# A change to a kernel

A Trainium2 kernel in raw Bass. Each change is traced through the code before it is run; then its result is given, and at the end why.

## The inputs

From the reference program:

~~~python
kernel_name = 'mk_xattn_seq_d2_seqx_r4_15ef7e'
~~~

The reference program's inputs, by name, type and shape:

~~~text
x: float32 [2, 512, 512]
ctx_2048: float32 [2, 1024, 512]
mask_Bx1xSxS2_ff0: float32 [2, 1, 512, 1024]
L0_xattn_Wq: float32 [512, 512]
L0_xattn_bq: float32 [512]
L0_xattn_Wk: float32 [512, 128]
L0_xattn_bk: float32 [128]
L0_xattn_Wv: float32 [512, 128]
L0_xattn_bv: float32 [128]
L0_xattn_Wo: float32 [512, 512]
L0_xattn_bo: float32 [512]
L0_xattn_gamma: float32 [512]
L0_xattn_beta: float32 [512]
L1_xattn_ln1_scale: float32 [512]
L1_xattn_ln1_offset: float32 [512]
L1_xattn_wq1: float32 [512, 2048]
L1_xattn_bq1: float32 [2048]
L1_xattn_wk1: float32 [512, 2048]
L1_xattn_bk1: float32 [2048]
L1_xattn_wv1: float32 [512, 2048]
L1_xattn_bv1: float32 [2048]
L1_xattn_wo1: float32 [2048, 512]
L1_xattn_bo1: float32 [512]
L1_xattn_bias_k1: float32 [1, 1, 16, 128]
L1_xattn_bias_v1: float32 [1, 1, 16, 128]
L1_xattn_ln2_scale: float32 [512]
L1_xattn_ln2_offset: float32 [512]
L1_xattn_wq2: float32 [512, 2048]
L1_xattn_bq2: float32 [2048]
L1_xattn_wk2: float32 [512, 2048]
L1_xattn_bk2: float32 [2048]
L1_xattn_wv2: float32 [512, 2048]
L1_xattn_bv2: float32 [2048]
L1_xattn_wo2: float32 [2048, 512]
L1_xattn_bo2: float32 [512]
L1_xattn_bias_k2: float32 [1, 1, 16, 128]
L1_xattn_bias_v2: float32 [1, 1, 16, 128]
L1_xattn_ln_mlp_scale: float32 [512]
L1_xattn_ln_mlp_offset: float32 [512]
L1_xattn_w_fc1: float32 [512, 2048]
L1_xattn_b_fc1: float32 [2048]
L1_xattn_w_fc2: float32 [2048, 512]
L1_xattn_b_fc2: float32 [512]
~~~

## The kernel

This version passes the check below. Parts that the changes do not touch are left out, as marked.

~~~python
from contextlib import ExitStack
import numpy as np
import concourse.bass as bass
from concourse import mybir
F32 = mybir.dt.float32
F32R = mybir.dt.float32r
BF16 = mybir.dt.bfloat16
F16 = mybir.dt.float16
ALU = mybir.AluOpType
ACT = mybir.ActivationFunctionType
AX = mybir.AxisListType
P = 128
B, L, S, D = 2, 512, 1024, 512
CT, LT, ST = D // P, L // P, S // P
KVH, GROUPS, HD = 8, 4, 16
NH0 = KVH * GROUPS
LAYERS, HEADS, KD = 2, 16, 128
PAIRS = HEADS // 2
F = 2048
FPAIRS = F // 256
# ... lines 21 to 40 stand in the diff
U_END = [u + (PAIRS - 1) * U_PAIR for u in U_LOOP]
U_B = U_END[-1] + 12 + U_MLP
F_Q0, F_K0, F_Q1, F_K1, F_V = 0, (1, 2), 3, (4, 5), (6, 7, 8, 9)
FS_K0, FS_K1, FS_V, FS_Q0, FS_Q1 = (0, 1), (2, 3), (4, 5, 6, 9), 7, 8
F_PAIR = 10
QK_B = 2 + LAYERS * PAIRS + FPAIRS // 2
# ... lines 47 to 51 left out
def build(nc, d):
    with ExitStack() as ctx:
        sems = {}
        def sem(name):
            sems[name] = ctx.enter_context(nc.semaphore(name))
            return sems[name]
        start = (nc.sbuf_base + 31) // 32 * 32
        at = [start]
        def sb(name, shape, dt, n=1):
            size = int(np.prod(shape[1:])) * (2 if dt in (BF16, F16) else 4)
            made = []
            for i in range(n):
                made.append(nc.alloc_sbuf_tensor_at(name if n == 1 else f"{name}{i}", shape, dt, offset=at[0]))
                at[0] += (size + 31) // 32 * 32
            return made[0] if n == 1 else made
        ctxT = sb("ctxT", [P, CT, S], F32R, 2)
        hT = sb("hT", [P, CT, L], F32R, 2)
        x_res = sb("x_res", [P, LT, D], F32)
# ... lines 70 to 72 left out
        stg_o = sb("stg_o", [P, 2, D], F32)
# ... lines 74 to 77 left out
        cols0 = sb("cols0", [P, 5], F32)
# ... lines 79 to 81 left out
        mean_var = sb("mean_var", [P, LT, 2], F32)
        lnv = sb("lnv", [P, 5, LT], F32)
# ... lines 84 to 87 left out
        mask = sb("mask", [P, LT, S], F32)
        loop0 = at[0]
        sm = sb("sm", [P, S], F32, 2)
        p0 = sb("p0", [P, S], F32, 2)
        p16 = [sb(f"p16_{i}", [P, ST, P], F16, 2) for i in range(2)]
        end0 = at[0]
        at[0] = loop0
        w0q = sb("w0q", [P, CT, D], F32R, 2)
        w0kv = sb("w0kv", [P, CT, 256], F32R, 2)
        assert at[0] <= end0
        at[0] = inputs_at = end0
# ... lines 99 to 105 stand in the diff
        ends = [at[0]]
        at[0] = parts_at
        parts = sb("parts", [P, 3, 512], BF16, 2)
        at[0] = inputs_at
        st_ctx = sb("st_ctx", [P, CT, S], F32)
        st_x = sb("st_x", [P, CT, L], F32)
# ... lines 112 to 145 left out
        ps_s = [ctx.enter_context(nc.psum_tensor(f"ps_s{i}", [P, S], F32)) for i in range(2)]
        ps_t = [ctx.enter_context(nc.psum_tensor(f"ps_t{i}", [P, 512], F32)) for i in range(2)]
        ps_m = [ctx.enter_context(nc.psum_tensor(f"ps_m{i}", [P, 512], F32)) for i in range(2)]
        scr_k = nc.dram_tensor("scr_k", [2, P, 3, 512], BF16, kind="Internal").ap()
        scr_q = nc.dram_tensor("scr_q", [4, P, 3, 512], BF16, kind="Internal").ap()
        const_in = sem("const_in")
# ... lines 152 to 158 stand in the diff
        qk_hi, qk_lo = sem("qk_hi"), sem("qk_lo")
        v_hi, v_lo = sem("v_hi"), sem("v_lo")
        o_hi, o_lo = sem("o_hi"), sem("o_lo")
        bank_filled = sem("bank_filled")
# ... lines 163 to 169 stand in the diff
        row_added = sem("row_added")
        var_done, sqrt_done, ln_done = sem("var_done"), sem("sqrt_done"), sem("ln_done")
        turn_filled, h_done, h_hi, h_lo = sem("turn_filled"), sem("h_done"), sem("h_hi"), sem("h_lo")
        col_done = sem("col_done")
        proj_hi, proj_lo = sem("proj_hi"), sem("proj_lo")
        s_filled, raw_done, nm_done, exp_done = sem("s_filled"), sem("raw_done"), sem("nm_done"), sem("exp_done")
        t_filled, t_hi, t_lo = sem("t_filled"), sem("t_hi"), sem("t_lo")
        px_copied, c_hi, c_lo = sem("px_copied"), sem("c_hi"), sem("c_lo")
        den_done = sem("den_done")
        g_hi, g_lo, mlp_out = sem("g_hi"), sem("g_lo"), sem("mlp_out")
        out_ready, batch_done = sem("out_ready"), sem("batch_done")
        apart_sp, apart_pe, apart_dve = sem("apart_sp"), sem("apart_pe"), sem("apart_dve")
        dve_step = sem("dve_step")
# ... lines 183 to 187 left out
        def q_all(h):
            return [x[:] for x in qT[h]]
        def v_tiles(i):
            return [x[:, 2 * i:2 * i + 2, :] for x in v]
# ... lines 192 to 194 left out
        def _(sp):
            for dst, name in ((cols, "cols"), (cols0, "cols0"), (colf, "colf"), (lnc, "lnc"), (bv0, "bv0")):
                src = d[name]
                sp.dma_start(dst[:], src.partition_broadcast(P) if name == "bv0" else src).then_inc(const_in, 16)
            def apart():
                sp.sem_inc(apart_sp, 1)
            def load_row(k, i):
                sp.wait_ge(row_added, k + 1)
                sp.dma_start(row[:], d["rows"][i, :].partition_broadcast(P)).then_inc(row_in, 16)
            def load_qk(use, src):
                sp.wait_ge(qk_lo, 2 * use + 2)
                sp.dma_start(stg_qk[:], src).then_inc(qk_in, 16)
            def load_v(use, src):
                sp.wait_ge(v_lo, use + 1)
                sp.dma_start(stg_v[:], src).then_inc(v_in, 16)
            def load_o(use, src):
                sp.wait_ge(o_lo, use + 1)
                sp.dma_start(stg_o[:], src).then_inc(o_in, 16)
            def load_bv(k, f):
                sp.wait_ge(proj_lo, 2 + F_PAIR * k)
                sp.dma_start(bv_row[:], d["bv"][f, :].partition_broadcast(P)).then_inc(bv_in, 16)
            def inputs(b):
                sp.dma_start(st_kv[:], d["w0kv"]).then_inc(kv_in, 16)
                sp.dma_start(st_ctx[:], d["ctxT"][b, :, :, :]).then_inc(ctx_in, 16)
                sp.dma_start(st_x[:], d["xT"][b, :, :, :]).then_inc(x_in, 16)
                load_qk(b * QK_B, d["w0q"])
            def batch(b, last):
                sp.wait_ge(batch_done, b + 1)
                sp.dma_start(mask[:], d["mask"][b, :, :, :]).then_inc(mask_in, 16)
                sp.dma_start(x_res[:], d["x"][b, :, :, :]).then_inc(xres_in, 16)
                load_row(b * TURNS, 0)
                sp.dma_start(stg_o[:], d["rows0"].partition_broadcast(P)).then_inc(rows0_in, 16)
                load_qk(b * QK_B + 1, d["w0o"])
                for i in range(6):
                    sp.wait_ge(part_done, b * 6 + i + 1)
                    scr = scr_k[i, :, :, :] if i < 2 else scr_q[i - 2, :, :, :]
                    sp.dma_start(scr, parts[i % 2][:]).then_inc(scr_out, 16)
                    sp.wait_ge(scr_out, 16 * (b * 6 + i + 1))
                    apart()
                    for j in range(len(Q_ORDER)):
                        part = (K_ORDER if i < 2 else Q_ORDER)[j]
                        rows_j = slice(HD * j, HD * j + HD)
# ... lines 237 to 243 stand in the diff
                    load_qk(b * QK_B + 3 + f, d["wqk"][f + 1, :, :, :])
                load_qk(b * QK_B + 2, d["wqk"][0, :, :, :])
                for y in range(LAYERS):
                    pair_loads(y * PAIRS)
                    load_row(b * TURNS + 1 + y, y + 1)
                    if y == 0:
                        sp.wait_ge(row_added, b * TURNS + 3)
                        apart()
                    with sp.Fori(0, PAIRS - 1) as pr:
# ... lines 253 to 259 left out
                for j in range(FPAIRS // 2):
                    if j < FPAIRS // 2 - 1:
                        load_qk(b * QK_B + 3 + V_B + j, d["wqk"][V_B + 1 + j, :, :, :])
                    elif not last:
                        sp.wait_ge(h_lo, CT * (b * TURNS + 4))
# ... lines 265 to 267 left out
                for lt in range(LT):
                    sp.wait_ge(out_ready, b * LT + lt + 1)
                    sp.dma_start(d["out"][b, :, lt, :], x_res[:, lt, :]).then_inc(out_done, 16)
                sp.wait_ge(out_done, 16 * LT * (b + 1))
# ... lines 272 to 407 left out
        def _(act):
            def copy(out, in_):
                return nc.scalar.activation(out, in_, ACT.Copy)
            def split_w0(use, w):
                act.wait_ge(qk_in, 16 * (use + 1))
                copy(w[0][:].rearrange("p (s c) n -> p s (c n)", s=2), stg_qk[:]).then_inc(qk_hi, 2)
            def split_qk(use, slot):
                act.wait_ge(qk_in, 16 * (use + 1))
                copy(wa[0][:, slot].rearrange("p c n -> p (c n)"), stg_qk[:, slot, :]).then_inc(qk_hi, 1)
            def split_v(use):
                act.wait_ge(v_in, 16 * (use + 1))
                copy(wa[0][:, 2].rearrange("p c n -> p (c n)"), stg_v[:]).then_inc(v_hi, 1)
            def split_o(use):
                act.wait_ge(o_in, 16 * (use + 1))
                copy(wo[0][:], stg_o[:]).then_inc(o_hi, 1)
            def root(k):
                act.wait_ge(var_done, k + 1)
                nc.scalar.activation(lnv[:, 1, :], lnv[:, 0, :], ACT.Sqrt).then_inc(sqrt_done, 1)
            def turn_hi(k):
                for i, c in enumerate(TURN_ORDER):
                    act.wait_ge(h_done, CT * k + i + 1)
                    copy(hT[0][:, c, :], h_fea[:, c, :]).then_inc(h_hi, 1)
            with act.Fori(0, B) as b:
                act.wait_ge(kv_in, 16 * (b + 1))
                copy(w0kv[0][:], st_kv[:]).then_inc(in_hi, 1)
                act.wait_ge(ctx_in, 16 * (b + 1))
                for c in range(CT):
                    copy(ctxT[0][:, c, :], st_ctx[:, c, :]).then_inc(in_hi, 1)
                act.wait_ge(x_in, 16 * (b + 1))
                copy(hT[0][:], st_x[:]).then_inc(in_hi, 1)
                split_w0(b * QK_B, w0q)
                act.wait_ge(in_lo, (b + 1) * (CT + 1))
                act.wait_ge(kv_lo, b + 1)
# ... lines 441 to 454 stand in the diff
                exp0(0)
                exp0(1)
                with act.Fori(0, KVH - 1) as kv:
                    t0 = (b * KVH + kv) * STEPS0
                    for t in range(STEPS0):
                        step0(t, True)
                t0 = (b * KVH + KVH - 1) * STEPS0
                for t in range(STEPS0):
                    step0(t, t + 2 < STEPS0)
                for i, c in enumerate(TURN_ORDER):
                    act.wait_ge(turn_filled, CT * (b * TURNS) + i + 1)
                    copy(hT[0][:, c, :], turned_bank(c)).then_inc(h_hi, 1)
                for y in range(LAYERS):
                    def hi_proj(n, k, dst):
                        act.wait_ge(bank_free, n0 + n + 3)
                        x = proj[k % 2][:]
                        if len(dst[0].shape) == 3:
                            x = x.rearrange("p (s n) -> p s n", s=2)
                        copy(dst[0], x).then_inc(proj_hi, 1)
                    def exp(t):
                        h, lt, i = t // LT % 2, t % LT, t % STEPS
                        act.wait_ge(nm_done, T + t + 1)
                        nc.scalar.activation(pext[:, i:i + 1], lb[:, h, lt:lt + 1], ACT.Exp,
                                             bias=nm[:, i:i + 1], scale=SCALE1)
                        nc.scalar.activation(p[t % 2][:], ps_s[t % 2][:], ACT.Exp, bias=nm[:, i:i + 1],
                                             scale=SCALE1, accum_out=sums[:, i:i + 1]).then_inc(exp_done, 1)
                    def turned(t):
                        off = (t % 2) * P
                        for q in range(2):
                            act.wait_ge(t_filled, 2 * (T + t) + q + 1)
                            copy(pT[t // 2 % 2][0][:, 4 * q:4 * q + 4, off:off + P],
                                 ps_t[q][:].rearrange("p (s n) -> p s n", s=4)).then_inc(t_hi, 1)
                    def extra_weights(n, j):
                        act.wait_ge(bank_filled, n0 + n + 1)
                        copy(pextb[j % 2][:], ps_m[n % 2][:, 256:512]).then_inc(px_copied, 1)
                    def c_halves(n, j):
                        act.wait_ge(bank_free, n0 + n + 3)
                        h, off = j // 2, (j % 2) * 256
                        copy(cT[0][:, h, off:off + 256], cf[j % 2][:]).then_inc(c_hi, 1)
# ... lines 494 to 497 left out
                    start, vs = (T_START, T_V) if y == 0 else (L_START, L_V)
                    if y == 0:
                        split_qk(b * QK_B + 2, 0)
                        split_qk(b * QK_B + 2, 1)
                        split_v(it)
                        root(b * TURNS)
                        for i in range(2):
                            hi_proj(T_K0[i], FS_K0[i], k_half(0, i))
                        for i in range(2):
                            hi_proj(T_K1[i], FS_K1[i], k_half(1, i))
                    root(b * TURNS + 1 + y)
                    for i in range(2):
# ... lines 510 to 521 stand in the diff
                    turned(1)
                    exp(3)
                    split_qk(b * QK_B + 3 + f0, 1)
                    with act.Fori(0, PAIRS - 1) as pr:
                        it = b * V_B + f0 + pr
                        f = f0 + pr
                        T = it * STEPS
                        n0 = b * U_B + U_LOOP[y] + pr * U_PAIR
                        for t in range(2, STEPS + 2):
                            turned(t)
                            if t == 4:
                                hi_proj(K0[0], F_K0[0], k_half(0, 0))
                            if t == 5:
                                hi_proj(K0[1], F_K0[1], k_half(0, 1))
                            if t == 8:
                                hi_proj(K1[1], F_K1[1], k_half(1, 1))
# ... lines 538 to 591 left out
                def gelu(fp):
                    act.wait_ge(g_lo, (b * FPAIRS + fp) * 2 + 2)
                    for i in range(2):
                        act.wait_ge(bank_filled, b * U_B + U_B - U_MLP + 2 * fp + i + 1)
                        nc.scalar.activation(g[i][:], ps_m[i][:], ACT.Gelu,
                                             bias=colf[:, fp * 2 + i:fp * 2 + i + 1]).then_inc(bank_free, 1)
# ... lines 598 to 614 left out
        def _(pe):
            def passes(out, lhs, rhs, n_tiles, start=True, stop=True):
                for c in range(n_tiles):
                    for i, (x, y) in enumerate(PASSES):
                        mm = nc.tensor.matmul(out, lhs(x, c), rhs(y, c), start=start and c == 0 and i == 0,
                                              stop=stop and c == n_tiles - 1 and i == 2)
                return mm
            def free(n):
                pe.wait_ge(bank_free, n + 1)
            def turn(k, src, ready=None):
                for lt in range(LT):
                    if ready is not None:
                        pe.wait_ge(ln_done, ready + lt + 1)
                    for c in TURN_ORDER:
                        mm = nc.tensor.transpose(turned_bank(c)[:, lt * P:(lt + 1) * P],
                                                 src[:, lt, c * P:(c + 1) * P], ident[:])
                        if lt == LT - 1:
                            mm.then_inc(turn_filled, 1)
            def apart():
                pe.sem_inc(apart_pe, 1)
            pe.wait_ge(const_made, 2)
            pe.sem_inc(pv0_done, 2)
            with pe.Fori(0, B) as b:
                nb = b * U_B
                pe.wait_ge(kv_lo, b + 1)
                pe.wait_ge(in_lo, b * (CT + 1) + CT)
                for i in range(2):
# ... lines 642 to 669 stand in the diff
                                              k_stack[:, bass.ds(head, 1), n * 512:(n + 1) * 512],
                                              start=True, stop=True)
                    mm.then_inc(s0_filled, 1)
                def turned0(t):
                    pe.wait_ge(exp0_done, t0 + t + 1)
                    for q in range(2):
                        pe.wait_ge(t0_lo, 2 * (t0 + t) + q + 1)
                        for s in range(4):
                            st = 4 * q + s
                            mm = nc.tensor.transpose(ps_t[q][:, s * P:(s + 1) * P],
                                                     p0[t % 2][:, st * P:(st + 1) * P], ident[:])
                        mm.then_inc(t0_filled, 1)
                def values0(t):
# ... lines 683 to 685 left out
                    pe.wait_ge(t0_lo, 2 * (t0 + t + 1) + 2)
                    for st in range(ST):
                        for x in range(2):
                            mm = nc.tensor.matmul(ps_m[lt % 2][:, gr * VW:gr * VW + 49], p16[t % 2][x][:, st, :],
                                                  v3[:, st, bass.ds(kv, 1), 0:49],
                                                  start=st == 0 and x == 0, stop=st == ST - 1 and x == 1)
                    mm.then_inc(pv0_done, 1)
                kv, turns0 = 0, b * KVH
                t0 = turns0 * STEPS0
                for t in range(3):
                    scores0(t)
                turned0(0)
                scores0(3)
                with pe.Fori(0, KVH - 1) as kv:
                    turns0 = b * KVH + kv
# ... lines 701 to 706 stand in the diff
                t0 = turns0 * STEPS0
                for t in range(1, STEPS0):
                    turned0(t)
                    if t + 3 < STEPS0:
                        scores0(t + 3)
                    values0(t - 1)
                values0(STEPS0 - 1)
                n0 = nb + U_PROJ0
# ... lines 715 to 717 left out
                pe.wait_ge(qk_lo, 2 * (b * QK_B) + 6)
                for lt in range(LT):
                    free(n0 + T_OUT + lt)
                    passes(ps_m[(T_OUT + lt) % 2][:], lambda x, c: hT[x][:, c, lt * P:(lt + 1) * P],
                           lambda y, c: w0o[y][:, c, :], CT).then_inc(bank_filled, 1)
                for y in range(LAYERS):
                    def project(n, slot, h, src, tokens):
                        free(n0 + n)
                        passes(ps_m[n % 2][:], lambda x, c: wa[x][:, slot, c, h * P:(h + 1) * P],
                               lambda q, c: src[q][:, c, tokens], CT).then_inc(bank_filled, 1)
                    def project_k(n, h, i):
                        project(n, 1, h, ctxT, slice(i * 512, (i + 1) * 512))
                    def project_q(n, h):
                        project(n, 0, h, hT, slice(0, L))
                    def project_v(n, i):
                        free(n0 + n)
                        for s in range(2):
                            st = 2 * i + s
                            mm = passes(ps_m[n % 2][:, s * 256:(s + 1) * 256],
                                        lambda x, c: ctxT[x][:, c, st * P:(st + 1) * P],
                                        lambda q, c: wa[q][:, 2, c, :], CT)
                        mm.then_inc(bank_filled, 1)
                    def projected(k):
                        pe.wait_ge(proj_lo, F0 + k + 3)
                    def extra_logits(n, k, h):
                        free(n0 + n)
                        projected(k)
                        for lt in range(LT):
                            for x in range(2):
                                mm = nc.tensor.matmul(ps_m[n % 2][:, 2 * lt:2 * lt + 2],
# ... lines 748 to 750 left out
                    def scores(t):
                        h, lt = t // LT % 2, t % LT
                        for n in range(2):
                            mm = passes(ps_s[t % 2][:, n * 512:(n + 1) * 512],
# ... lines 755 to 757 left out
                    def turned(t):
                        pe.wait_ge(exp_done, T + t + 1)
                        for q in range(2):
                            pe.wait_ge(t_lo, 2 * (T + t) + q + 1)
                            for s in range(4):
                                st = 4 * q + s
                                mm = nc.tensor.transpose(ps_t[q][:, s * P:(s + 1) * P],
                                                         p[t % 2][:, st * P:(st + 1) * P], ident[:])
                            mm.then_inc(t_filled, 1)
                    def values(n, j):
# ... lines 768 to 774 left out
                        passes(ps_m[n % 2][:, 0:256], lambda x, st: v[x][:, st, h * P:(h + 1) * P],
                               lambda q, st: pT[j % 2][q][:, st, :], ST).then_inc(bank_filled, 1)
                    def output(ns, h, lts):
                        pe.wait_ge(c_lo, 4 * it + 2 * h + 2)
                        for n, lt in zip(ns, lts):
                            free(n0 + n)
                            passes(ps_m[n % 2][:], lambda x, c: cT[x][:, h, lt * P:(lt + 1) * P],
                                   lambda q, c: wo[q][:, h, :], 1).then_inc(bank_filled, 1)
# ... lines 783 to 785 left out
                    if y == 0:
                        start, vs = T_START, T_V
                        pe.wait_ge(qk_lo, 2 * (b * QK_B + 2) + 4)
                        for i in range(2):
                            project_k(T_K0[i], 0, i)
                        for i in range(2):
                            project_k(T_K1[i], 1, i)
# ... lines 793 to 810 stand in the diff
                    scores(3)
                    with pe.Fori(0, PAIRS - 1) as pr:
                        it = b * V_B + f0 + pr
                        f = f0 + pr
                        F0, T = (it + 1) * F_PAIR, it * STEPS
                        n0 = nb + U_LOOP[y] + pr * U_PAIR
                        turned(2)
                        projected(FS_Q1 - F_PAIR)
                        scores(4)
                        pe.wait_ge(qk_lo, 2 * (b * QK_B + 3 + f) + 3)
                        project_q(Q0, 0)
# ... lines 822 to 825 left out
                        pe.wait_ge(qk_lo, 2 * (b * QK_B + 3 + f) + 4)
# ... lines 827 to 913 left out
                def product(fp):
                    pe.wait_ge(o_lo, b * O_B + V_B + fp + 2)
                    for i in range(2):
                        pe.wait_ge(g_lo, (b * FPAIRS + fp) * 2 + i + 3)
                        for lt in range(LT):
                            mm = passes(ps_s[lt // 2][:, (lt % 2) * 512:(lt % 2 + 1) * 512],
# ... lines 920 to 929 left out
        def _(dve):
            step = [0, 0]
            def link(ins):
                step[1] += 1
                ins.then_inc(dve_step, 1)
                dve.wait_ge(dve_step, step[0] + step[1])
            def apart():
                dve.sem_inc(apart_dve, 1)
# ... lines 938 to 941 left out
            sub = ALU.subtract
# ... lines 943 to 949 left out
            def norm(k, eps, between):
                for lt in range(LT):
                    mm = nc.vector.bn_stats(stats[:, lt, :], x_res[:, lt, :])
                link(mm)
                apart()
                for lt in range(LT):
                    mm = nc.vector.bn_aggr(mean_var[:, lt, :], stats[:, lt, :])
# ... lines 957 to 965 left out
            def normal(out, lt):
                return nc.vector.tensor_scalar(out[:, lt, :], x_res[:, lt, :], mean_var[:, lt, 0:1],
                                               lnv[:, 4, lt:lt + 1], sub, ALU.mult)
# ... lines 969 to 971 left out
            def features(k, col):
# ... lines 973 to 976 left out
                for i, c in enumerate(TURN_ORDER):
                    dve.wait_ge(turn_filled, CT * k + i + 1)
                    nc.vector.tensor_scalar(h_fea[:, c, :], turned_bank(c), column(0, c), column(1, c),
                                            ALU.mult, ALU.add).then_inc(h_done, 1)
                for i in range(2, CT):
                    c = TURN_ORDER[i]
                    dve.wait_ge(h_hi, CT * k + i + 1)
                    nc.vector.tensor_tensor(hT[1][:, c, :], h_fea[:, c, :], f32(hT[0][:, c, :]), sub).then_inc(h_lo, 1)
            with dve.Fori(0, B) as b:
                nb = b * U_B
                section(b * DVE_B)
                for c in range(CT):
                    dve.wait_ge(in_hi, b * (CT + 2) + 1 + c + 1)
                    nc.vector.tensor_tensor(ctxT[1][:, c, :], st_ctx[:, c, :], f32(ctxT[0][:, c, :]), sub)\
                        .then_inc(in_lo, 1)
                dve.wait_ge(in_hi, (b + 1) * (CT + 2))
                nc.vector.tensor_tensor(hT[1][:], st_x[:], f32(hT[0][:]), sub).then_inc(in_lo, 1)
                def three_parts(i, n, col, scale):
                    dve.wait_ge(bank_filled, nb + n + 1)
                    t, u = tmp0[0][:], tmp0[1][:]
                    link(nc.vector.tensor_scalar(t, ps_m[n % 2][:], col, scale, ALU.add, ALU.mult))
                    dve.sem_inc(bank_free, 1)
                    if i >= 2:
                        dve.wait_ge(scr_out, 16 * (b * 6 + i - 1))
                    part = parts[i % 2]
                    link(nc.vector.tensor_copy(part[:, 0, :], t))
                    link(nc.vector.tensor_tensor(u, t, part[:, 0, :], sub))
                    link(nc.vector.tensor_copy(part[:, 1, :], u))
                    nc.vector.tensor_tensor(part[:, 2, :], u, part[:, 1, :], sub).then_inc(part_done, 1)
# ... lines 1006 to 1016 stand in the diff
                    u = tmp0[1][:, 0:256].rearrange("p (s a e) -> p s a e", s=2, e=HD)
                    dst = [v3[:, 2 * i:2 * i + 2, :, x * HD:(x + 1) * HD] for x in range(3)]
                    link(nc.vector.tensor_copy(dst[0], t))
                    link(nc.vector.tensor_tensor(u, t, dst[0], sub))
# ... lines 1021 to 1028 stand in the diff
                def maxima0(t):
                    lt, i = t % STEPS0 // GROUPS, t % 2
                    if t >= 2:
# ... lines 1032 to 1050 stand in the diff
                    nc.vector.reciprocal(rden0[:], out[:, :, 48])
                    nc.vector.tensor_reduce(red0[:], out[:, :, 0:48].rearrange("p g (x e) -> p g e x", x=3),
                                            AX.X, ALU.add).then_inc(pv0_free, 1)
                    dve.wait_ge(pv0_free, turns0 * LT + lt + 3)
                    dst = a0[:, lt, bass.ds(kv * GROUPS * HD, GROUPS * HD)].rearrange("p (g e) -> p g e", g=GROUPS)
                    nc.vector.tensor_tensor(dst, red0[:], rden0[:].unsqueeze(2).to_broadcast([P, GROUPS, HD]),
                                            ALU.mult).then_inc(a0_done, 1)
                def step0(t, ahead=True):
# ... lines 1059 to 1074 stand in the diff
                    for t in range(2, STEPS0 + 2):
                        step0(t)
                        if t % GROUPS == 1:
                            normalised(t // GROUPS - 1)
                kv, turns0 = KVH - 1, b * KVH + KVH - 1
                t0 = turns0 * STEPS0
                for t in range(2, STEPS0):
                    step0(t, t + 2 < STEPS0)
# ... lines 1083 to 1085 left out
                n0 = nb + U_PROJ0
                for i, c in enumerate(TURN_ORDER):
                    dve.wait_ge(h_hi, CT * (b * TURNS) + i + 1)
                    nc.vector.tensor_tensor(hT[1][:, c, :], turned_bank(c), f32(hT[0][:, c, :]), sub).then_inc(h_lo, 1)
                dve.wait_ge(row_added, b * TURNS + 2)
                for lt in range(LT):
                    dve.wait_ge(bank_filled, n0 + T_OUT + lt + 1)
                    nc.vector.tensor_tensor(x_res[:, lt, :], ps_m[(T_OUT + lt) % 2][:], x_res[:, lt, :], ALU.add)\
                        .then_inc(bank_free, 1)
                for y in range(LAYERS):
                    def column(kind, h):
                        return cols[:, bass.ds(at_cols + kind * HEADS + h, 1)]
                    def add_column(n, k, kind, h):
                        dve.wait_ge(bank_filled, n0 + n + 1)
                        dve.wait_ge(proj_lo, F0 + k + 1)
                        nc.vector.tensor_scalar(proj[k % 2][:], ps_m[n % 2][:], column(kind, h), None, ALU.add)\
                            .then_inc(bank_free, 1)
                    def add_bv(n, k):
                        dve.wait_ge(bank_filled, n0 + n + 1)
                        dve.wait_ge(proj_lo, F0 + k + 1)
                        nc.vector.tensor_tensor(proj[k % 2][:].rearrange("p (s n) -> p s n", s=2),
                                                ps_m[n % 2][:].rearrange("p (s n) -> p s n", s=2),
                                                bv_row[:].unsqueeze(1).to_broadcast([P, 2, 256]), ALU.add)\
                            .then_inc(bank_free, 1)
# ... lines 1110 to 1114 left out
                    def extra_logits(n, h):
                        dve.wait_ge(bank_filled, n0 + n + 1)
                        src = ps_m[n % 2][:, 0:2 * LT].rearrange("p (l x) -> p l x", x=2)
# ... lines 1118 to 1129 left out
                    def turned(t):
                        off = (t % 2) * P
                        for q in range(2):
                            dve.wait_ge(t_hi, 2 * (T + t) + q + 1)
                            part = [x[:, 4 * q:4 * q + 4, off:off + P] for x in pT[t // 2 % 2]]
                            nc.vector.tensor_tensor(part[1], ps_t[q][:].rearrange("p (s n) -> p s n", s=4),
                                                    f32(part[0]), sub).then_inc(t_lo, 1)
                    def extra_value(n, j):
                        h = j // 2
                        dve.wait_ge(px_copied, 4 * it + j + 1)
                        dve.wait_ge(bank_filled, n0 + n + 1)
                        if j >= 2:
                            dve.wait_ge(c_lo, 4 * it + j - 1)
                        nc.vector.scalar_tensor_tensor(out=cf[j % 2][:], in0=pextb[j % 2][:],
                                                       scalar=column(3, h), in1=ps_m[n % 2][:, 0:256],
                                                       op0=ALU.mult, op1=ALU.add).then_inc(bank_free, 1)
                    def denominators(h):
                        hs = slice(h * LT, (h + 1) * LT)
                        dve.wait_ge(exp_done, T + (h + 1) * LT)
                        nc.vector.tensor_tensor(z[:, hs], sums[:, hs], pext[:, hs], ALU.add).then_inc(den_done, 1)
                        dve.wait_ge(den_done, 4 * it + 2 * h + 1)
                        nc.vector.reciprocal(r[:, hs], z[:, hs]).then_inc(den_done, 1)
                    def output(ns, h, lts):
                        dve.wait_ge(den_done, 4 * it + 2 * h + 2)
                        for n, lt in zip(ns, lts):
                            dve.wait_ge(bank_filled, n0 + n + 1)
                            t = h * LT + lt
                            nc.vector.scalar_tensor_tensor(
                                out=x_res[:, lt, :], in0=ps_m[n % 2][:], scalar=r[:, t:t + 1],
                                in1=x_res[:, lt, :], op0=ALU.mult, op1=ALU.add).then_inc(bank_free, 1)
# ... lines 1160 to 1163 left out
                    if y == 0:
                        start, vs = T_START, T_V
                        def k0():
                            for i in range(2):
                                add_column(T_K0[i], FS_K0[i], 1, 0)
# ... lines 1169 to 1184 stand in the diff
                        apart()
                    section(b * DVE_B + DVE_PROJ0 + DVE_OUT0 + y * DVE_NORM, DVE_OUT0 if y == 0 else DVE_NORM)
                    def v01():
                        dve.wait_ge(bv_in, 16 * (it + 1))
                        for i in range(y, 2):
                            add_bv(vs[i], FS_V[i])
                    norm(b * TURNS + 1 + y, EPS1, v01)
# ... lines 1192 to 1205 stand in the diff
                    maxima(3)
                    dve.wait_ge(row_added, b * TURNS + 3 + y)
                    apart()
                    with dve.Fori(0, PAIRS - 1) as pr:
                        it = b * V_B + f0 + pr
                        F0, T = (it + 1) * F_PAIR, it * STEPS
                        n0 = nb + U_LOOP[y] + pr * U_PAIR
                        at_this = y * 4 * HEADS + pr * 2
                        at_next = at_this + 2
                        for t in range(2, STEPS + 2):
# ... lines 1216 to 1218 left out
                            if t == 7:
                                add_column(Q1, F_Q1, 0, 1)
# ... lines 1221 to 1293 left out
                dve.wait_ge(bank_free, nb + U_B - U_MLP + 2)
# ... lines 1295 to 1298 left out
                for fp in range(FPAIRS):
                    for i in range(2):
                        dve.wait_ge(g_hi, (b * FPAIRS + fp) * 2 + i + 1)
                        nc.vector.tensor_tensor(gT[fp % 2][i][1][:], g[i][:], f32(gT[fp % 2][i][0][:]), sub)\
# ... lines 1303 to 1305 left out
                for lt in range(LT):
                    nc.vector.tensor_tensor(x_res[:, lt, :], ps_s[lt // 2][:, (lt % 2) * 512:(lt % 2 + 1) * 512],
                                            x_res[:, lt, :], ALU.add).then_inc(out_ready, 1)
                dve.wait_ge(out_ready, LT * (b + 1))
                dve.sem_inc(batch_done, 1)
# ... lines 1311 to 1317 stand in the diff
    x, c = i["x"], i["ctx_2048"]
    def tiles(w):
        return w.reshape(-1, P, w.shape[1]).transpose(1, 0, 2)
    def both(name):
        return [i[f"L1_xattn_{name}{y}"] for y in (1, 2)]
    d = {
# ... lines 1324 to 1326 left out
        "mask": i["mask_Bx1xSxS2_ff0"].reshape(B, LT, P, S).transpose(0, 2, 1, 3),
        "w0q": tiles(i["L0_xattn_Wq"]).reshape(P, 2, CT * 256),
        "w0o": tiles(i["L0_xattn_Wo"]).reshape(P, 2, CT * 256),
        "w0kv": tiles(np.concatenate([i["L0_xattn_Wk"], i["L0_xattn_Wv"]], axis=1)),
        "cols0": np.concatenate([i["L0_xattn_bq"].reshape(CT, P).T, i["L0_xattn_bk"].reshape(1, P).T], axis=1),
# ... lines 1332 to 1360 left out
~~~

## The check

Each version is built for the chip and then run in the instruction-level simulator with its race detector on. The run must end, and the outputs must be finite and agree with the reference within bounds. A version can fail by a data race, a semaphore race, a deadlock, NaN or inf, wrong values, a read of memory that it has not written, or a refusal by the build. The simulator fills memory that was never written with NaN and refuses most reads of bytes that still belong to an earlier tile.

## Change 1, to the kernel above

~~~diff
--- before.py
+++ after.py
@@ -21,20 +21,21 @@
 SCALE0 = HD ** -0.5
 SCALE1 = KD ** -0.5
 EPS0, EPS1 = 1e-6, 1e-5
-LOG_P_TOP = float(np.log(4096.0))
+P_TOP = 4096.0
 Q_ORDER = (0, 0, 1, 1, 0, 2)
 K_ORDER = (0, 1, 0, 1, 2, 0)
 STACK = HD * len(Q_ORDER)
 VW = 64
 STEPS0 = LT * GROUPS
 STEPS = 2 * LT
-T_OUT, T_K0, T_K1, T_V, T_START = 0, (4, 5), (6, 7), (8, 9, 10), 11
-S_Q0, S_EX0, S_Q1, S_V3, S_EX1, U_START = range(6)
+P_Q, P_V = (2, 7, 8, 9), (3, 4, 5, 6)
+T_OUT, T_K0, T_K1, T_V, T_START = 0, (4, 5), (6, 7), (8, 9), 10
+S_V2, S_Q0, S_Q1, S_EX0, S_EX1, S_V3, U_START = range(7)
 PV = (1, 3, 8, 15)
 Q0, K0, EX0, OUT0, Q1 = 0, (2, 4), 5, (6, 7, 9, 11), 10
 K1, EX1, V, OUT1 = (12, 13), 14, (16, 17, 19, 22), (18, 20, 21, 23)
 L_PV, L_K0, L_OUT0, L_K1 = (0, 3, 7, 11), (1, 2), (4, 6, 8, 10), (5, 9)
-L_V, L_OUT1, L_START = (12, 17, 18), (13, 14, 15, 16), 19
+L_V, L_OUT1, L_START = (12, 17), (13, 14, 15, 16), 18
 E_PV, E_OUT0, E_OUT1 = (0, 1, 4, 7), (2, 3, 5, 6), (8, 9, 10, 11)
 U_PROJ0, U_TAIL, U_PAIR, U_LAST, U_MLP = 10, T_START + U_START, 24, L_START + U_START, 2 * FPAIRS
 U_LOOP = [U_PROJ0 + U_TAIL + y * ((PAIRS - 1) * U_PAIR + U_LAST) for y in range(LAYERS)]
@@ -99,7 +100,7 @@
         w0o = sb("w0o", [P, CT, D], F32R, 2)
         parts_at = at[0]
         a0 = sb("a0", [P, LT, D], F32)
-        nm0 = sb("nm0", [P, 2], F32, 2)
+        nm0 = sb("nm0", [P, 2], F32)
         red0 = sb("red0", [P, GROUPS, HD], F32)
         rden0 = sb("rden0", [P, GROUPS], F32)
         tmp0 = sb("tmp0", [P, 512], F32, 2)
@@ -152,7 +153,7 @@
         xres_in, kv_in, ctx_in, x_in = sem("xres_in"), sem("kv_in"), sem("ctx_in"), sem("x_in")
         mask_in, row_in, rows0_in = sem("mask_in"), sem("row_in"), sem("rows0_in")
         qk_in, v_in, o_in, bv_in = sem("qk_in"), sem("v_in"), sem("o_in"), sem("bv_in")
-        scr_out, stack_in = sem("scr_out"), sem("stack_in")
+        scr_out, stack_in, stack_rest = sem("scr_out"), sem("stack_in"), sem("stack_rest")
         out_done = sem("out_done")
         const_made = sem("const_made")
         in_hi, in_lo, kv_lo = sem("in_hi"), sem("in_lo"), sem("kv_lo")
@@ -163,7 +164,7 @@
         bank_free = sem("bank_free")
         part_done = sem("part_done")
         v3_done = sem("v3_done")
-        s0_filled, raw0_done, max0_done, exp0_done = sem("s0_filled"), sem("raw0_done"), sem("max0_done"), sem("exp0_done")
+        s0_filled, max0_done, exp0_done = sem("s0_filled"), sem("max0_done"), sem("exp0_done")
         t0_filled, t0_hi, t0_lo = sem("t0_filled"), sem("t0_hi"), sem("t0_lo")
         pv0_done, pv0_free = sem("pv0_done"), sem("pv0_free")
         a0_done = sem("a0_done")
@@ -237,7 +238,7 @@
                         dst = (k_stack[rows_j, :, i * 512:(i + 1) * 512] if i < 2 else
                                q_stack[rows_j, (i - 2) * 8:(i - 1) * 8, :])
                         src = scr[:, part, :].rearrange("(a e) n -> e a n", e=HD)
-                        sp.dma_start(dst, src).then_inc(stack_in, 16)
+                        sp.dma_start(dst, src).then_inc(stack_in if i < 3 else stack_rest, 16)
                 def pair_loads(f, o=True):
                     load_v(b * V_B + f, d["wv"][f, :, :])
                     load_bv(b * V_B + f, f)
@@ -441,14 +442,15 @@
                 split_w0(b * QK_B + 1, w0o)
                 def exp0(t):
                     act.wait_ge(max0_done, t0 + t + 1)
-                    nc.scalar.activation(p0[t % 2][:], sm[t % 2][:], ACT.Exp,
-                                         bias=nm0[1][:, t % 2:t % 2 + 1]).then_inc(exp0_done, 1)
+                    nc.scalar.activation(p0[t % 2][:], sm[t % 2][:], ACT.Exp, bias=nm0[:, t % 2:t % 2 + 1],
+                                         scale=-1.0).then_inc(exp0_done, 1)
                 def step0(t, ahead):
                     act.wait_ge(pv0_done, t0 + t + 1)
                     for q in range(2):
                         act.wait_ge(t0_filled, 2 * (t0 + t) + q + 1)
-                        copy(p16[t % 2][0][:, 4 * q:4 * q + 4, :],
-                             ps_t[q][:].rearrange("p (s n) -> p s n", s=4)).then_inc(t0_hi, 1)
+                        nc.scalar.activation(p16[t % 2][0][:, 4 * q:4 * q + 4, :],
+                                             ps_t[q][:].rearrange("p (s n) -> p s n", s=4), ACT.Copy,
+                                             scale=P_TOP).then_inc(t0_hi, 1)
                     if ahead:
                         exp0(t + 2)
                 t0 = b * KVH * STEPS0
@@ -510,12 +512,12 @@
                         if y == 0 or i > 0:
                             hi_proj(vs[i], FS_V[i], v_tiles(i))
                     turn_hi(b * 3 + y)
-                    hi_proj(vs[2], FS_V[2], v_tiles(2))
+                    hi_proj(start + S_V2, FS_V[2], v_tiles(2))
                     hi_proj(start + S_Q0, FS_Q0, q_all(0))
+                    hi_proj(start + S_Q1, FS_Q1, q_all(1))
                     exp(0)
-                    hi_proj(start + S_Q1, FS_Q1, q_all(1))
+                    exp(1)
                     hi_proj(start + S_V3, FS_V[3], v_tiles(3))
-                    exp(1)
                     turned(0)
                     exp(2)
                     split_qk(b * QK_B + 3 + f0, 0)
@@ -642,28 +644,31 @@
                     free(nb + i)
                     passes(ps_m[i][:], lambda x, c: w0kv[x][:, c, 0:P],
                            lambda y, c: ctxT[y][:, c, i * 512:(i + 1) * 512], CT).then_inc(bank_filled, 1)
+                pe.wait_ge(in_lo, (b + 1) * (CT + 1))
+                pe.wait_ge(qk_lo, 2 * (b * QK_B) + 4)
+                def project_q0(i):
+                    free(nb + P_Q[i])
+                    passes(ps_m[P_Q[i] % 2][:], lambda x, c: w0q[x][:, c, i * P:(i + 1) * P],
+                           lambda y, c: hT[y][:, c, :], CT).then_inc(bank_filled, 1)
+                project_q0(0)
                 for i in range(4):
-                    free(nb + 2 + i)
+                    free(nb + P_V[i])
                     for s in range(2):
                         st = 2 * i + s
-                        mm = passes(ps_m[i % 2][:, s * 256:(s + 1) * 256],
+                        mm = passes(ps_m[P_V[i] % 2][:, s * 256:(s + 1) * 256],
                                     lambda x, c: ctxT[x][:, c, st * P:(st + 1) * P],
                                     lambda y, c: w0kv[y][:, c, :], CT)
                     mm.then_inc(bank_filled, 1)
-                pe.wait_ge(in_lo, (b + 1) * (CT + 1))
-                pe.wait_ge(qk_lo, 2 * (b * QK_B) + 4)
-                for i in range(4):
-                    free(nb + 6 + i)
-                    passes(ps_m[i % 2][:], lambda x, c: w0q[x][:, c, i * P:(i + 1) * P],
-                           lambda y, c: hT[y][:, c, :], CT).then_inc(bank_filled, 1)
-                pe.wait_ge(stack_in, 16 * 36 * (b + 1))
+                for i in range(1, 4):
+                    project_q0(i)
+                pe.wait_ge(stack_in, 16 * 18 * (b + 1))
                 pe.wait_ge(v3_done, b * 5 + 5)
                 apart()
                 def scores0(t):
                     lt, gr = divmod(t % STEPS0, GROUPS)
                     head = kv + t // STEPS0
                     if t >= 2:
-                        pe.wait_ge(raw0_done, t0 + t - 1)
+                        pe.wait_ge(max0_done, t0 + t - 1)
                     for n in range(2):
                         mm = nc.tensor.matmul(ps_s[t % 2][:, n * 512:(n + 1) * 512],
                                               q_stack[:, bass.ds(head * GROUPS + gr, 1), lt * P:(lt + 1) * P],
@@ -701,6 +706,8 @@
                     t0 = turns0 * STEPS0
                     for t in range(1, STEPS0 + 1):
                         turned0(t)
+                        if t + 3 == STEPS0:
+                            pe.wait_ge(stack_rest, 16 * 18 * (b + 1))
                         scores0(t + 3)
                         values0(t - 1)
                 kv, turns0 = KVH - 1, b * KVH + KVH - 1
@@ -793,18 +800,19 @@
                     else:
                         n0, start, vs = nb + U_END[y - 1], L_START, L_V
                     pe.wait_ge(v_lo, it + 2)
-                    for i in range(y, 3):
+                    for i in range(y, 2):
                         project_v(vs[i], i)
                     turn(b * TURNS + 1 + y, h_tok, (b * 3 + y) * LT)
+                    project_v(start + S_V2, 2)
                     pe.wait_ge(h_lo, CT * (b * TURNS + 2 + y))
                     project_q(start + S_Q0, 0)
+                    project_q(start + S_Q1, 1)
                     pe.wait_ge(col_done, 2 * (it + 1))
                     extra_logits(start + S_EX0, FS_Q0, 0)
                     scores(0)
-                    project_q(start + S_Q1, 1)
-                    project_v(start + S_V3, 3)
                     extra_logits(start + S_EX1, FS_Q1, 1)
                     scores(1)
+                    project_v(start + S_V3, 3)
                     turned(0)
                     scores(2)
                     turned(1)
@@ -1006,11 +1014,13 @@
                     dve.wait_ge(part_done, b * 6 + i + 1)
                 for i in range(2):
                     three_parts(i, i, cols0[:, 4:5], 1.0)
+                three_parts(2, P_Q[0], cols0[:, 0:1], SCALE0)
                 nc.vector.memset(v3[:, :, :, 48:49], 1.0).then_inc(v3_done, 1)
                 for i in range(4):
-                    dve.wait_ge(bank_filled, nb + 2 + i + 1)
+                    dve.wait_ge(bank_filled, nb + P_V[i] + 1)
                     t = tmp0[0][:, 0:256].rearrange("p (s n) -> p s n", s=2)
-                    link(nc.vector.tensor_tensor(t, ps_m[i % 2][:].rearrange("p (s n) -> p s n", s=2)[:, :, P:256],
+                    bank = ps_m[P_V[i] % 2][:].rearrange("p (s n) -> p s n", s=2)
+                    link(nc.vector.tensor_tensor(t, bank[:, :, P:256],
                                                  bv0[:].unsqueeze(1).to_broadcast([P, 2, P]), ALU.add))
                     dve.sem_inc(bank_free, 1)
                     t = tmp0[0][:, 0:256].rearrange("p (s a e) -> p s a e", s=2, e=HD)
@@ -1021,8 +1031,8 @@
                     link(nc.vector.tensor_copy(dst[1], u))
                     nc.vector.tensor_tensor(dst[2], u, dst[1], sub).then_inc(v3_done, 1)
                     dve.wait_ge(v3_done, b * 5 + i + 2)
-                for i in range(4):
-                    three_parts(2 + i, 6 + i, cols0[:, i:i + 1], SCALE0)
+                for i in range(1, 4):
+                    three_parts(2 + i, P_Q[i], cols0[:, i:i + 1], SCALE0)
                 section(b * DVE_B + DVE_PROJ0, DVE_PROJ0)
                 dve.wait_ge(mask_in, 16 * (b + 1))
                 apart()
@@ -1032,19 +1042,15 @@
                         dve.wait_ge(exp0_done, t0 + t - 1)
                     dve.wait_ge(s0_filled, t0 + t + 1)
                     apart()
-                    nc.vector.tensor_tensor_reduce(sm[i][:], ps_s[i][:], mask[:, lt, :], 1.0, -3.0e38,
-                                                   ALU.add, ALU.max, nm0[0][:, i:i + 1]).then_inc(raw0_done, 1)
-                def shift0(t):
-                    i = t % 2
-                    dve.wait_ge(raw0_done, t0 + t + 1)
-                    nc.vector.tensor_scalar(nm0[1][:, i:i + 1], nm0[0][:, i:i + 1], -1.0, LOG_P_TOP,
-                                            ALU.mult, ALU.add).then_inc(max0_done, 1)
+                    nc.vector.tensor_tensor_reduce(sm[i][:], ps_s[i][:], mask[:, lt, :], -1.0, 3.0e38,
+                                                   ALU.add, ALU.min, nm0[:, i:i + 1]).then_inc(max0_done, 1)
                 def lo0(t, q):
                     dve.wait_ge(t0_hi, 2 * (t0 + t) + q + 1)
                     part = p16[t % 2]
-                    nc.vector.tensor_tensor(part[1][:, 4 * q:4 * q + 4, :],
-                                            ps_t[q][:].rearrange("p (s n) -> p s n", s=4),
-                                            part[0][:, 4 * q:4 * q + 4, :], sub).then_inc(t0_lo, 1)
+                    nc.vector.scalar_tensor_tensor(out=part[1][:, 4 * q:4 * q + 4, :],
+                                                   in0=ps_t[q][:].rearrange("p (s n) -> p s n", s=4), scalar=P_TOP,
+                                                   in1=part[0][:, 4 * q:4 * q + 4, :],
+                                                   op0=ALU.mult, op1=sub).then_inc(t0_lo, 1)
                 def normalised(lt):
                     dve.wait_ge(pv0_done, t0 + (lt + 1) * GROUPS + 2)
                     out = ps_m[lt % 2][:, 0:GROUPS * VW].rearrange("p (g w) -> p g w", w=VW)
@@ -1059,16 +1065,15 @@
                     if ahead:
                         maxima0(t + 2)
                     lo0(t, 0)
-                    if ahead:
-                        shift0(t + 2)
                     lo0(t, 1)
                 turns0 = b * KVH
                 t0 = turns0 * STEPS0
                 for t in range(2):
                     maxima0(t)
-                    shift0(t)
                 for t in range(2):
                     step0(t)
+                dve.wait_ge(scr_out, 16 * 6 * (b + 1))
+                apart()
                 with dve.Fori(0, KVH - 1) as kv:
                     turns0 = b * KVH + kv
                     t0 = turns0 * STEPS0
@@ -1169,16 +1174,17 @@
                         dve.wait_ge(bank_free, n0 + LT + 2)
                         apart()
                         norm(b * TURNS, EPS0, k0)
-                        for lt in range(LT):
-                            mm = normal(x_res, lt)
-                        link(mm)
                         dve.wait_ge(rows0_in, 16 * (b + 1))
-                        for i, op in enumerate((ALU.mult, ALU.add)):
+                        apart()
+                        for i, (col, op) in enumerate(((mean_var[:, :, 0], sub), (lnv[:, 4, :], ALU.mult))):
                             for lt in range(LT):
-                                mm = nc.vector.tensor_tensor(x_res[:, lt, :], x_res[:, lt, :], stg_o[:, i, :], op)
+                                mm = nc.vector.scalar_tensor_tensor(
+                                    out=x_res[:, lt, :], in0=x_res[:, lt, :], scalar=col[:, lt:lt + 1],
+                                    in1=stg_o[:, i, :], op0=op, op1=(ALU.mult, ALU.add)[i])
                             link(mm)
-                        for i in range(2):
-                            add_column(T_K1[i], FS_K1[i], 1, 1)
+                            if i == 0:
+                                for i in range(2):
+                                    add_column(T_K1[i], FS_K1[i], 1, 1)
                     else:
                         n0, start, vs = nb + U_END[y - 1], L_START, L_V
                         dve.wait_ge(bank_free, n0 + L_OUT1[LT - 1] + 3)
@@ -1192,14 +1198,14 @@
                     tokens_normal()
                     extra_columns(it)
                     features(b * TURNS + 1 + y, y * 2 * CT)
-                    add_bv(vs[2], FS_V[2])
+                    add_bv(start + S_V2, FS_V[2])
                     add_column(start + S_Q0, FS_Q0, 0, 0)
+                    add_column(start + S_Q1, FS_Q1, 0, 1)
                     extra_logits(start + S_EX0, 0)
                     maxima(0, start + S_EX0)
-                    add_column(start + S_Q1, FS_Q1, 0, 1)
-                    add_bv(start + S_V3, FS_V[3])
                     extra_logits(start + S_EX1, 1)
                     maxima(1, start + S_EX1)
+                    add_bv(start + S_V3, FS_V[3])
                     turned(0)
                     maxima(2)
                     turned(1)
@@ -1311,7 +1317,7 @@
                 assert step[1] == DVE_NORM, step
 DVE_NORM = 2 + 5
 DVE_PROJ0 = 6 * 4 + 4 * 4
-DVE_OUT0 = DVE_NORM + 3
+DVE_OUT0 = DVE_NORM + 2
 DVE_B = DVE_PROJ0 + DVE_OUT0 + (LAYERS + 1) * DVE_NORM
 def laid_out(inputs):
     i = {k: np.asarray(v) for k, v in inputs.items()}
~~~

### Trace

1. The hunks in order.
   - Constants: `P_TOP` replaces the log. `P_Q`/`P_V` number the ps_m units of layer 0. T_V and L_V lose an entry, and the `S_*` order changes.
   - `nm0` becomes one [P,2] tensor.
   - New semaphore `stack_rest`; `raw0_done` is gone.
   - SP: stack DMAs with i >= 3 count on `stack_rest`.
   - ACT: `exp0` uses scale -1, and the `p16` copy scales by 4096. The start-up order becomes V2, Q0, Q1, exp 0, exp 1, V3.
   - PE: q unit 0 goes before the V units. There are two stack waits. The start-up is reordered.
   - DVE: `three_parts(2)` comes early, `maxima0` is negated, `shift0` is removed, and `lo0` becomes a scalar_tensor_tensor. There is a scr_out wait, a fused layer-0 norm and a reordered start-up.
   - `DVE_OUT0` drops by one.

2. Unit counts. Before, T_START + U_START = 11 + 5 = 16; now 10 + 6 = 16. L: 19 + 5 = 24; now 18 + 6 = 24. U_TAIL, U_LAST and U_B keep their values and stay even, so `n % 2` still picks the bank. For T the new units are V2=10, Q0=11, Q1=12, EX0=13, EX1=14, V3=15. For L they are 18 to 23, and `L_V[1]=17` precedes them.

3. Layer-0 units. PE issues 0, 1 (K), 2 (q0), 3 to 6 (V), 7 to 9 (q1 to q3). DVE consumes `three_parts(0)`, `(1)`, `(2, P_Q[0])`, then `P_V[i]`, then `P_Q[1..3]`, which is the same order. Banks are 0,1,0,1,0,1,0,1,0,1 on both sides, through `P_V[i] % 2` and `n % 2`. `free(nb+n)` waits for n+1. `hi_proj` waits n+3 for unit n consumed, so n+1 means unit n-2 is consumed, the previous user of that bank.

4. Does the early q0 close a cycle? PE now waits full `in_lo` and `qk_lo` 4 before V. The `in_lo` increments come from DVE before any bank use, and ACT's `split_w0` follows only x_in. `three_parts(2)` then waits `scr_out >= 16*(b*6+1)`. SP reaches that DMA after part_done 1, `load_row` and `load_qk(b*QK_B+1)`. The latter needs qk_lo 2*b*QK_B+4, the very value PE waits for. Nothing printed there needs a V unit. The instructions that raise qk_lo and row_added are in left-out lines.

5. tmp0 and parts reuse. `three_parts` ends with `dve.wait_ge(part_done, b * 6 + i + 1)`, so the first V unit cannot overwrite tmp0[1] while it is read. parts[0] is rewritten at i=2 only after scr_out 1. There are 6*4 + 4*4 links as before, so DVE_PROJ0 still fits.

6. Do the heads read before `stack_rest` lie in what `stack_in` covers? `stack_in` counts i = 0, 1, 2: 18 DMAs, 288 per batch, and PE waits exactly that total. i=0,1 fill k_stack; i=2 fills q_stack slots 0 to 7, which are heads kv 0 and 1. The pre-loop scores use slots 0 to 3. In trip kv=0, t+3 runs 4 to 19: t+3 = 16 to 19 uses head 1, slots 4 to 7. The wait on `stack_rest` sits at t=13 of trip 0, before trip 1 scores head 2 (slot 8) from t=13. Later trips find it met. In batch 1 the threshold is 576, and those increments come after `batch_done`.

7. What did the old wait for 36 also guard? First, ps_m: q units 7 to 9 could still be unread when values start. `values0(t)` waits `t0_lo >= 2*(t0+t+1)+2`. `lo0` comes after `three_parts(5)` in DVE's program, and that ended by waiting part_done. The banks are therefore read out. Second, sm, p0 and p16 alias w0q and w0kv: sm is written after s0_filled, and PE's matmuls start and complete in program order, as the Trainium skill states of TensorE.

8. Third, `a0` is laid over `parts` (2*3072 = 6144 bytes inside 8192). A late scr DMA could read parts while `normalised` writes a0. `dve.wait_ge(scr_out, 16 * 6 * (b + 1))` stands before the loop. Steps 0 and 1 before it write no a0, and the first `normalised` is at t=5 of the loop. The last part is read out by then.

9. Softmax values. `tensor_tensor_reduce` with scale -1.0 and min gives sm = -(s+m) and nm0 = -max, taking the factor to act on the sum before the reduction, where the old 1.0 stood. `exp0` forms exp(-sm + nm0) = exp(s+m-max), at most 1. `p16` hi is 4096*p in fp16; lo is 4096*p - hi from the same PSUM bytes. The ones column carries the same 4096 into the denominator, so it cancels. ScalarE applies scale before the function, as the Trainium skill's ScalarE page says, so Copy with a scale is legal. `lo0` has one PSUM tensor input and one in SBUF, with an immediate scalar.

10. Removed `raw0_done`. Its PE wait became `max0_done >= t0+t-1`, meaning maxima t-2 has read ps_s[t%2]. ACT's exp waits max0_done t+1. DVE overwrites nm0[:, i], now read by ACT, only after `exp0_done >= t0+t-1`, which is exp t-2. The chain scores t, maxima t, exp t, turned t has no backward edge beyond t-2.

11. Fused norm. Pass 0: (x - mean) * row 0; pass 1: x * rstd + row 1, algebraically the old result. `col[:, lt:lt+1]` is a [P,1] SBUF scalar. Is `i` spoiled by the inner `for i in range(2)`? It runs after the uses in that trip, and enumerate sets i=1 anew. Links are 2, matching DVE_NORM + 2. The K1 `add_column` waits for units 6, 7 and for the K0 low halves, which ACT's `hi_proj` order allows. rows0_in is waited before stg_o is read.

12. Start-up of the layers. proj uses run V2 (6), Q0 (7), Q1 (8), V3 (9) on DVE and ACT, as the FS numbers require. DVE's Q1 waits for V2's low half. PE's EX0 waits on Q0 and EX1 on Q1 through `projected`, and both hi copies now precede exp(0) on ACT. exp(1) needs maxima(1), after scores(1); V3 follows on all three engines. `project_q` still follows the h_lo wait. `project_v(start + S_V2, 2)` after the turn goes to bank 0 under `free`. The lines defining turned_bank are left out, but V2 in that bank was unread across the turn before this change too. `split_qk` into slot 0 follows exp(2), hence both q projections.

13. Weighing. No fault was met. The riskiest new access is a0 over parts once PE stopped waiting for all stack DMAs, closed by the wait on scr_out 96*(b+1). Next is the early scoring of head 1, closed by i=2 covering slots 0 to 7. What remains is left-out Pool code and the reduce's scale semantics. The forecast is that the version passes.

Verdict before the run: it passes the check (chance of passing: 85 in 100).

### Result

The version passed the check.

## Why change 1 passed

A near version failed with a data race:

~~~text
RaceCondition: Single-core race (core 0)
WRITE(a0_86) without proper synchronization with prior op READ(parts0_92) that updates scr_out to 80, but this WRITE only waited on scr_out >= 64. The prior op is SDMA packets on HWDGE queue of SP (qSPDynamicHW) engines 0,1,2,3,4,5,6,7,8,9,10,11,12,13,14,15 (#42 on engine 0).
Prior Instruction I-213 :  SP DMACopy wait:S[part_done]>=5 out=[dt.bfloat16@scr_q_set+393216:[[1536, 128], [1, 1536]]] in=[dt.bfloat16@parts0_92_set:[[1536, 128], [1, 1536]]] queue=qSPDynamicHW mode=Copy oob_is_err=True cce_op=AluOpType.bypass single_packet=False ant_dge_precooked=True  update:S[scr_out]+=16
[cut]
~~~

From that version to this one:

~~~diff
--- before.py
+++ after.py
@@ -1073,4 +1073,6 @@
                 for t in range(2):
                     step0(t)
+                dve.wait_ge(scr_out, 16 * 6 * (b + 1))
+                apart()
                 with dve.Fori(0, KVH - 1) as kv:
                     turns0 = b * KVH + kv
~~~

`a0` lies over `parts`: both begin at `parts_at`. The two `parts` tensors take 2 × 3072 = 6144 bytes per partition, and `a0` takes 8192.

Before the change, PE waited `16 * 36 * (b + 1)` on `stack_in` before any layer-0 score. SP issues a part's stack copies only after `sp.wait_ge(scr_out, 16 * (b * 6 + i + 1))`, so that wait also implied that every scratch copy had finished reading `parts`. PE now waits for 18 copies, i = 0 to 2. Its `stack_rest` wait comes at t = 13, while DVE's first `normalised` is at t = 5.

The near version shows the gap. Its message names the write of `a0` against a read of `parts0` that brings `scr_out` to 80. That is the fifth copy, i = 4. DVE had waited only for 64, which is the value `16 * (b * 6 + i - 1)` takes in `three_parts` at i = 5, b = 0.

The added `dve.wait_ge(scr_out, 16 * 6 * (b + 1))` requires 96 in batch 0 before the loop holding the first `a0` write. The deciding rule comes from the message: an engine's write over the source of a DMA on SP's queue needs a wait that covers that DMA's completion. The DMA page says that only the full semaphore count shows that completion.

On a chip. No chip run of this version is shown, and a pass in the simulator leaves that open.

The trace in hindsight. The forecast was right. Step 8 decided it: it found that `a0` covers `parts`, and that no `a0` write precedes t = 5 of the loop, after the `scr_out` wait. The near version's message confirms the hazard.

No step's conclusion is false. Step 4 says that `split_w0` follows only x_in, but its first line also waits on `qk_in`; the step's conclusion does not change. Step 9 guessed that -1.0 acts on the sum before the min; the pass likely settles that for the simulator. Steps 4 and 12 rested partly on left-out lines (`qk_lo`, `row_added`, `turned_bank`); the pass shows no deadlock or race there in the simulator. Step 13's mention of Pool code is a guess, as no such code is printed.

To carry over. When a wait is split or lowered so that consumers start earlier, list every buffer it protected indirectly, including tensors laid over a DMA's source. Check that each later writer still has a wait that covers every one of those DMAs whose source it overwrites.
